# A change to a kernel

A Trainium2 kernel in Tile for eight cores. Each change is traced through the code before it is run; then its result is given, and at the end why.

## The inputs

From the reference program:

~~~python
kernel_name = 'mk_adaln_d1_jaxref_r2_014875'
~~~

The reference program's inputs, by name, type and shape, before any split over the cores:

~~~text
L0_attn_x: bfloat16 [8, 1024, 512]
L0_attn_ln_w: bfloat16 [2, 512]
L0_attn_ln_b: bfloat16 [2, 512]
L0_attn_in_proj_w: bfloat16 [2, 2192, 512]
L0_attn_conv_w: bfloat16 [2, 1152, 4]
L0_attn_conv_b: bfloat16 [2, 1152]
L0_attn_dt_bias: bfloat16 [2, 16]
L0_attn_A_log: bfloat16 [2, 16]
L0_attn_D: bfloat16 [2, 16]
L0_attn_rms_w: bfloat16 [2, 1024]
L0_attn_out_proj_w: bfloat16 [2, 512, 1024]
L0_ffn_W_r: bfloat16 [512, 512]
L0_ffn_W_k: bfloat16 [512, 512]
L0_ffn_W_v: bfloat16 [512, 512]
L0_ffn_mu_r: bfloat16 [512]
L0_ffn_mu_k: bfloat16 [512]
L0_c: bfloat16 [8, 512]
L0_wmod: bfloat16 [512, 3072]
~~~

## The kernel

This version passes the check below. Lines that stand in the diff are not repeated here, as marked.

~~~python
import concourse.bass as bass
import concourse.tile as tile
from concourse import mybir
from concourse.masks import make_identity, make_upper_triangular
from concourse.kernels.custom_comms.mesh import tile_mesh_allgather_device
F32 = mybir.dt.float32
I32 = mybir.dt.int32
BF = mybir.dt.bfloat16
ACT = mybir.ActivationFunctionType
OP = mybir.AluOpType
D = 512
DI = 1024
NH = 16
# ... lines 14 to 23 stand in the diff
def input_shard_spec():
    b = ("core_a", "core_b", "hbm")
    return {"L0_attn_x": (b, None, None), "L0_c": (b, None)}
def kernel(tc, ins, outs):
    nc = tc.nc
    out = outs[0]
    x_in = ins["L0_attn_x"]
    v, s, g, t = nc.vector, nc.scalar, nc.gpsimd, nc.tensor
    with (
# ... lines 33 to 64 stand in the diff
            woT.append(const.tile([128, 8, D], BF, name=f"woT{l}"))
        nc.sync.dma_start_transpose(out=winT[0][:], in_=ins["L0_attn_in_proj_w"][0])
        nc.sync.dma_start_transpose(out=woT[0][:], in_=ins["L0_attn_out_proj_w"][0])
        nc.sync.dma_start_transpose(out=winT[1][:], in_=ins["L0_attn_in_proj_w"][1])
        nc.sync.dma_start_transpose(out=woT[1][:], in_=ins["L0_attn_out_proj_w"][1])
        wf = {}
# ... lines 71 to 209 stand in the diff
                v.tensor_tensor(out=o[:], in0=sg[:], in1=ab[:], op=OP.mult)
                return o
            late["ga"] = gate(2, 1.0)
            late["gb"] = gate(5, 0.5)
            ps = B()
            for j in range(8):
                if j % 4 == 0:
# ... lines 217 to 223 stand in the diff
            late["sbc"] = sbc
        def fold_rms(l):
# ... lines 226 to 282 stand in the diff
            y0 = sm("y0")
            v.tensor_scalar(out=y0[:], in0=u[:], scalar1=-0.30685282, scalar2=1.0, op0=OP.mult, op1=OP.add)
            v.tensor_tensor(out=y0[:], in0=y0[:], in1=u[:], op=OP.mult)
            E0 = sm("E0")
            s.activation(E0[:], y0[:], ACT.Exp)
            den, num = sm("den"), sm("num")
            v.scalar_tensor_tensor(out=den[:], in0=u[:], scalar=1.0, in1=E0[:], op0=OP.add, op1=OP.add)
            v.scalar_tensor_tensor(out=num[:], in0=u[:], scalar=1.0, in1=E0[:], op0=OP.add, op1=OP.subtract)
            v.reciprocal(out=den[:], in_=den[:])
            v.tensor_tensor(out=num[:], in0=num[:], in1=den[:], op=OP.mult)
            v.scalar_tensor_tensor(out=y0[:], in0=num[:], scalar=2.0, in1=y0[:], op0=OP.mult, op1=OP.add)
# ... lines 294 to 300 stand in the diff
            E1 = sm("E0")
            s.activation(E1[:], ld[:], ACT.Exp)
            den, num = sm("den"), sm("num")
            v.tensor_tensor(out=den[:], in0=dt[:], in1=E1[:], op=OP.add)
            v.tensor_tensor(out=num[:], in0=dt[:], in1=E1[:], op=OP.subtract)
# ... lines 306 to 414 stand in the diff
                    pbt = B((128, 128), BF)
                    t.transpose(pbt[:], BC[:, sl], ident[:])
                    Bt = Btt[ci]
                    v.tensor_copy(out=Bt[:, 64:128], in_=pbt[:, 0:HD])
                    pst = B()
                    t.matmul(pst[:], Bt[:, 64:192], xw[:, 0:8, :].rearrange("p h d -> p (h d)"), start=True, stop=False)
                    t.matmul(pst[:], Bt[:, 0:128], xw[:, 8:16, :].rearrange("p h d -> p (h d)"), start=False, stop=True)
                    if c == 0:
                        Sf = const.tile([128, 512], F32, name=f"S{l}")
                        v.tensor_copy(out=Sf[:], in_=pst[:])
                    else:
# ... lines 426 to 456 stand in the diff
                pyt = B((128, 8, 128), BF)
                for k in range(8):
                    t.transpose(pyt[:, k, :], sz[:, k * 128:(k + 1) * 128], ident[:])
                yT = G2([128, 8, 128])
                v.tensor_copy(out=yT[:], in_=pyt[:])
                po = B()
                for k in range(8):
                    t.matmul(po[:], yT[:, k, :], woT[l][:, k, :], start=k == 0, stop=k == 7)
# ... lines 465 to 519 stand in the diff
                g.tensor_tensor(out=o[:], in0=rv[:], in1=x1[j][:], op=OP.add)
# ... lines 521 to 526 stand in the diff
                ffn(st - 2)
            if 0 <= st - 1 < NB:
                mamba(1, st - 1)
# ... lines 530 to 534 stand in the diff
~~~

## The check

Each version is built for the chip and then run in the instruction-level simulator with its race detector on. The run must end, and the outputs must be finite and agree with the reference within bounds. A version can fail by a data race, a semaphore race, a deadlock, NaN or inf, wrong values, a read of memory that it has not written, or a refusal by the build. The simulator fills memory that was never written with NaN and refuses most reads of bytes that still belong to an earlier tile. Tile gives a tile its slot at its first write; tiles of one tag take their slots in the order in which the code first writes them, while other ready work may be reordered; a deadlock over slots is found when the kernel is built. The race detector takes semaphore waits and drains, with what follows from them, as order. Queue order serves between TensorE's matmuls and transposes, except in the row-tile case below; on another engine it does not order a compute instruction's write after an earlier compute instruction's read, whatever the distance. It also counts as data races, when nothing orders them, two engines on one PSUM bank and 32-partition quadrant, reads included; two matmuls from different row tiles of one tiling mode into one bank and quadrant; and two Pool instructions in which different Q7 cores both read or both write the same 16 partitions, the cores being counted from each operand's start partition. A wait on an engine's compute instruction covers its earlier compute instructions. Most reads of SBUF or PSUM bytes last written under another tensor's name are refused, padding included.

## Change 1, to the kernel above

~~~diff
--- before.py
+++ after.py
@@ -14,10 +14,10 @@
 HD = 64
 DP = 2192
 L = 1024
-BT = 256
-NB = L // BT
-NCH = BT // 128
-N = NCH * NH
+BLOCKS = [2, 2, 2, 2]
+NB = len(BLOCKS)
+NCH = max(BLOCKS)
+BT = NCH * 128
 EPS = 1e-5
 LN2 = 0.6931471805599453
 GROUPS = [list(range(8))]
@@ -33,32 +33,51 @@
         tc.sbuf_pool(name="const", bufs=1) as const,
         tc.sbuf_pool(name="work", bufs=2) as work,
         tc.sbuf_pool(name="small", bufs=2) as small,
-        tc.psum_pool(name="psA", bufs=2) as psA,
-        tc.psum_pool(name="psB", bufs=4) as psB,
+        tc.psum_pool(name="psB", bufs=8) as psB,
         tc.tile_pool(name="dram", bufs=3, space=bass.MemoryType.DRAM) as dram,
     ):
-        def A():
-            return psA.tile([128, 1024], F32, name="A")
         def B(shape=(128, 512), dt=F32):
             return psB.tile(list(shape), dt, name="B")
         def G2(shape, dt=BF):
-            return work.tile(list(shape), dt, name="g2", bufs=11)
-        c_col = const.tile([128, 4], BF, name="c_col")
-        nc.sync.dma_start(out=c_col[:], in_=ins["L0_c"][0, :].rearrange("(k p) -> p k", p=128),
-                          allow_slow_non_contiguous=True)
+            return work.tile(list(shape), dt, name="g2", bufs=9)
+        def F2(shape, dt=BF):
+            return work.tile(list(shape), dt, name="f2", bufs=8)
+        def TH():
+            return work.tile([128, 512], BF, name="th", bufs=4)
+        vrow = const.tile([128, 128], BF, name="vrow")
+        v.memset(vrow[:], 0.0)
+        wrow = const.tile([32, 512], BF, name="wrow")
+        v.memset(wrow[:], 0.0)
+        rows = ((0, ins["L0_c"][:, :].rearrange("o (k p) -> (o k) p", p=128)),
+                (4, ins["L0_attn_ln_w"][:, :].rearrange("l (k p) -> (l k) p", p=128)),
+                (12, ins["L0_attn_ln_b"][:, :].rearrange("l (k p) -> (l k) p", p=128)),
+                (20, ins["L0_attn_rms_w"][:, :].rearrange("l (k p) -> (l k) p", p=128)),
+                (36, ins["L0_ffn_mu_r"][:].rearrange("(k p) -> k p", p=128)),
+                (40, ins["L0_ffn_mu_k"][:].rearrange("(k p) -> k p", p=128)))
+        for r0, ap in rows:
+            nc.scalar.dma_start(out=vrow[r0:r0 + ap.shape[0]], in_=ap)
         wm_view = ins["L0_wmod"][:, :].rearrange("(k p) n -> p k n", p=128)
         def load_wmod(i):
             res = []
             for q in range(2):
-                w = G2([128, 2, 512])
+                w = F2([128, 2, 512])
                 nc.scalar.dma_start(out=w[:], in_=wm_view[:, 2 * q:2 * q + 2, i * 512:(i + 1) * 512])
                 res += [w[:, 0, :], w[:, 1, :]]
             return res
         def load_x(c):
             xt = work.tile([128, D], BF, name="xt")
-            nc.scalar.dma_start(out=xt[:], in_=x_in[0, c * 128:(c + 1) * 128, :])
+            nc.sync.dma_start(out=xt[:], in_=x_in[0, c * 128:(c + 1) * 128, :])
             return xt
         wm_pre = {1: load_wmod(1), 0: load_wmod(0)}
+        x_pre = {c: load_x(c) for c in range(2)}
+        nc.scalar.dma_start(out=wrow[0:18], in_=ins["L0_attn_conv_w"][:, :, :].rearrange("l (f p) q -> (l f) (p q)", p=128))
+        rb = const.tile([128, 3, 2, NH], BF, name="rb")
+        for i, n in enumerate(("dt_bias", "A_log", "D")):
+            nc.scalar.dma_start(out=rb[:, i], in_=ins[f"L0_attn_{n}"][:, :].unsqueeze(0).to_broadcast([128, 2, NH]))
+        crow = const.tile([128, 1152], BF, name="crow")
+        v.memset(crow[:], 0.0)
+        for l in range(2):
+            nc.scalar.dma_start(out=crow[32 * l:32 * l + 1], in_=ins["L0_attn_conv_b"][l].unsqueeze(0))
         winT, woT = [], []
         for l in range(2):
             winT.append(const.tile([128, 4, DP], BF, name=f"winT{l}"))
@@ -71,139 +90,131 @@
         for n in "rkv":
             wf[n] = const.tile([128, 4, D], BF, name=f"w{n}T")
             nc.sync.dma_start_transpose(out=wf[n][:], in_=ins[f"L0_ffn_W_{n}"][:, :])
-        def col(name, ap, k):
-            ti = small.tile([128, k], BF, name="colb")
-            nc.gpsimd.dma_start(out=ti[:], in_=ap.rearrange("(k p) -> p k", p=128), allow_slow_non_contiguous=True)
-            f = const.tile([128, k], F32, name=name)
-            v.tensor_copy(out=f[:], in_=ti[:])
-            return f
-        def row_bcast(name, ap, n):
-            ti = const.tile([128, n], BF, name=name)
-            nc.gpsimd.dma_start(out=ti[:], in_=ap.unsqueeze(0).to_broadcast([128, n]))
-            return ti
         ident = const.tile([128, 128], BF, name="ident")
         make_identity(nc, ident[:])
+        pv0 = B((128, 128), BF)
+        t.transpose(pv0[:], vrow[:], ident[:])
+        vcol = const.tile([128, 44], F32, name="vcol")
+        v.tensor_copy(out=vcol[:], in_=pv0[:, 0:44])
+        c_col = vcol[:, 0:4]
+        lnw = [vcol[:, 4:8], vcol[:, 8:12]]
+        lnb = [vcol[:, 12:16], vcol[:, 16:20]]
+        rmsw = [vcol[:, 20:28], vcol[:, 28:36]]
+        mur, muk = vcol[:, 36:40], vcol[:, 40:44]
+        mhalf = const.tile([128, 1], F32, name="mhalf")
+        g.memset(mhalf[:], -0.5)
+        cf = small.tile([128, 4], F32, name="cf")
+        th0 = small.tile([128, 4], F32, name="cth")
+        s.activation(th0[:], c_col, ACT.Tanh, scale=0.5)
+        v.tensor_scalar(out=cf[:], in0=c_col, scalar1=0.5, scalar2=None, op0=OP.mult)
+        csf = const.tile([128, 4], F32, name="csf")
+        v.scalar_tensor_tensor(out=csf[:], in0=th0[:], scalar=1.0, in1=cf[:], op0=OP.add, op1=OP.mult)
+        cs = const.tile([128, 3, 4], BF, name="cs")
+        for i in range(3):
+            v.tensor_copy(out=cs[:, i], in_=csf[:])
+            if i < 2:
+                v.tensor_tensor(out=csf[:], in0=csf[:], in1=cs[:, i], op=OP.subtract)
+        csb = const.tile([128, 12, 128], BF, name="csb")
+        v.tensor_copy(out=csb[:], in_=cs[:].rearrange("p i k -> p (i k)").unsqueeze(2).to_broadcast([128, 12, 128]))
+        def mod_row(i):
+            w = wm_pre.pop(i, None) or load_wmod(i)
+            ps = B()
+            for q in range(3):
+                for k in range(4):
+                    t.matmul(ps[:], csb[:, 4 * q + k, :], w[k], start=q + k == 0, stop=q + k == 5)
+            return ps
+        ca1 = const.tile([128, D], BF, name="ca1")
+        v.tensor_scalar(out=ca1[:], in0=mod_row(1)[:], scalar1=1.0, scalar2=None, op0=OP.add)
+        sa = const.tile([128, D], BF, name="sa")
+        v.tensor_copy(out=sa[:], in_=mod_row(0)[:])
         U = const.tile([128, 128], F32, name="U")
         make_upper_triangular(nc, U[:], 1.0, True)
         ones = const.tile([128, 128], F32, name="ones")
-        g.memset(ones[:], 1.0)
-        mhalf = const.tile([128, 1], F32, name="mhalf")
-        g.memset(mhalf[:], -0.5)
-        crow = const.tile([128, 1152], BF, name="crow")
-        v.memset(crow[:], 0.0)
+        v.memset(ones[:], 1.0)
+        Lt, Rt, C0t, C1t, Btt, Pt, Ft = [], [], [], [], [], [], []
+        for i in range(3):
+            lt = const.tile([99, NCH, 2, 128], BF, name=f"Lt{i}")
+            if i == 0:
+                v.memset(lt[:], 0.0)
+                for q in range(2):
+                    sl = lt[0:96, :, q, 64 * q:64 * q + 64]
+                    g.affine_select(out=sl, in_=sl, compare_op=OP.is_ge, fill=-1e9, base=-32,
+                                    pattern=[[0, NCH], [-1, 64]], channel_multiplier=1)
+                v.memset(lt[0:32], 0.0)
+                v.memset(lt[96:99], 1.0)
+                for q, fill in enumerate((0.0, -1e9)):
+                    sl = lt[96:99, :, :, 64 * q:64 * q + 64].rearrange("p c q s -> p (c q) s")
+                    g.affine_select(out=sl, in_=sl, compare_op=OP.is_ge, fill=fill, base=1,
+                                    pattern=[[0, 2 * NCH], [0, 64]], channel_multiplier=-1)
+            else:
+                v.tensor_copy(out=lt[:], in_=Lt[0][:])
+            Lt.append(lt)
+            c0 = const.tile([128, BT], BF, name=f"C0{i}")
+            c1 = const.tile([128, BT], BF, name=f"C1{i}")
+            v.memset(c0[64:128], 0.0)
+            v.memset(c1[0:64], 0.0)
+            C0t.append(c0)
+            C1t.append(c1)
+            Ft.append(const.tile([96, NCH, 128], BF, name=f"Ft{i}"))
+        for i in range(2):
+            rt = const.tile([99, NH, 128], BF, name=f"Rt{i}")
+            if i == 0:
+                v.memset(rt[:], 0.0)
+                r2 = rt[0:96].rearrange("p h (q t) -> p (h q) t", q=2)
+                g.affine_select(out=r2, in_=r2, compare_op=OP.not_equal, fill=1.0, base=-32,
+                                pattern=[[0, 2 * NH], [-1, 64]], channel_multiplier=1)
+                for p0 in (0, -16):
+                    g.affine_select(out=rt[0:32], in_=rt[0:32], compare_op=OP.not_equal, fill=-1.0, base=p0,
+                                    pattern=[[-1, NH], [0, 128]], channel_multiplier=1)
+                v.memset(rt[96:99, :, 0:64], 1.0)
+            else:
+                v.tensor_copy(out=rt[:], in_=Rt[0][:])
+            Rt.append(rt)
+            bt = const.tile([128, 192], BF, name=f"Bt{i}")
+            v.memset(bt[:], 0.0)
+            Btt.append(bt)
+            pt = const.tile([128, NCH, 4, 32], BF, name=f"Pt{i}")
+            v.memset(pt[:], 0.0)
+            Pt.append(pt)
         hot = []
         for l in range(2):
             o = const.tile([128, BT], BF, name=f"hot{l}")
             v.memset(o[:], 0.0)
             v.memset(o[32 * l:32 * l + 1], 1.0)
             hot.append(o)
-        lnw, lnb, rmsw, dtb, negA, diag, DI_ = [], [], [], [], [], [], []
-        for l in range(2):
-            lnw.append(col(f"lnw{l}", ins["L0_attn_ln_w"][l], 4))
-            lnb.append(col(f"lnb{l}", ins["L0_attn_ln_b"][l], 4))
-            dtb.append(row_bcast(f"dtb{l}", ins["L0_attn_dt_bias"][l], NH))
-            al = row_bcast(f"al{l}", ins["L0_attn_A_log"][l], NH)
+        pw0 = B((128, 4, 32), BF)
+        wr = wrow[:].rearrange("r (p q) -> r q p", q=4)
+        for q in range(4):
+            t.transpose(pw0[:, q, :], wr[:, q, :], ident[0:32, 0:32])
+        cw = const.tile([128, 18, 4], BF, name="cw")
+        v.tensor_scalar(out=cw[:], in0=pw0[:, :, 0:18].rearrange("p q f -> p f q"), scalar1=0.5, scalar2=None, op0=OP.mult)
+        dtb, negA, diag, DI_ = [], [], [], []
+        def layer_consts(l):
+            dtb.append(rb[:, 0, l])
             na = const.tile([128, NH], F32, name=f"negA{l}")
-            s.activation(na[:], al[:], ACT.Exp)
+            s.activation(na[:], rb[:, 1, l], ACT.Exp)
             v.tensor_scalar(out=na[:], in0=na[:], scalar1=-1.0, scalar2=None, op0=OP.mult)
             negA.append(na)
-            cw = small.tile([128, 9, 4], BF, name="cw")
-            nc.gpsimd.dma_start(out=cw[:], in_=ins["L0_attn_conv_w"][l].rearrange("(k p) q -> p k q", p=128))
-            v.tensor_scalar(out=cw[:], in0=cw[:], scalar1=0.5, scalar2=None, op0=OP.mult)
+            cr = crow[32 * l:32 * l + 1]
+            v.tensor_scalar(out=cr, in0=cr, scalar1=0.5, scalar2=None, op0=OP.mult)
             dg = const.tile([128, 36, 128], BF, name=f"diag{l}")
-            v.tensor_tensor(out=dg[:], in0=ident[:].unsqueeze(1).to_broadcast([128, 36, 128]),
-                            in1=cw[:].rearrange("p a b -> p (a b)").unsqueeze(2).to_broadcast([128, 36, 128]), op=OP.mult)
+            wq = cw[:, 9 * l:9 * l + 9].rearrange("p f q -> p (f q)")
+            for a, b in ((32, 36), (0, 16), (16, 32)):
+                v.tensor_tensor(out=dg[:, a:b], in0=ident[:].unsqueeze(1).to_broadcast([128, b - a, 128]),
+                                in1=wq[:, a:b].unsqueeze(2).to_broadcast([128, b - a, 128]), op=OP.mult)
             diag.append(dg)
-            cr = crow[32 * l:32 * l + 1]
-            nc.gpsimd.dma_start(out=cr, in_=ins["L0_attn_conv_b"][l].unsqueeze(0))
-            v.tensor_scalar(out=cr, in0=cr, scalar1=0.5, scalar2=None, op0=OP.mult)
-            dd = row_bcast(f"dd{l}", ins["L0_attn_D"][l], NH)
             di = const.tile([128, NH, 128], BF, name=f"DI{l}")
             v.tensor_tensor(out=di[:], in0=ident[:].unsqueeze(1).to_broadcast([128, NH, 128]),
-                            in1=dd[:].unsqueeze(2).to_broadcast([128, NH, 128]), op=OP.mult)
+                            in1=rb[:, 2, l].unsqueeze(2).to_broadcast([128, NH, 128]), op=OP.mult)
             DI_.append(di)
-            rmsw.append(col(f"rmsw{l}", ins["L0_attn_rms_w"][l], 8))
-        mur = col("mur", ins["L0_ffn_mu_r"][:], 4)
-        muk = col("muk", ins["L0_ffn_mu_k"][:], 4)
-        Lt, Rt, Mt, C0t, C1t, Btt, Pt, Ft = [], [], [], [], [], [], [], []
-        for i in range(2):
-            lt = const.tile([100, NCH, 128], BF, name=f"Lt{i}")
-            g.memset(lt[:], 0.0)
-            l4 = lt[:].rearrange("p c (q s) -> p c q s", q=2)
-            for p0, j0 in ((0, 1 - 16), (32, 17 - 16), (64, 33)):
-                for c in range(NCH):
-                    for q in range(2):
-                        g.affine_select(out=lt[p0:p0 + 32, c, 64 * q:64 * q + 64], in_=lt[p0:p0 + 32, c, 64 * q:64 * q + 64],
-                                        compare_op=OP.is_gt, fill=-1e9, base=j0, pattern=[[-1, 64]], channel_multiplier=1)
-            g.memset(lt[0:16], 0.0)
-            g.memset(lt[32:48], 0.0)
-            g.memset(lt[96:100], 1.0)
-            g.affine_select(out=lt[96:100, :, 0:64], in_=lt[96:100, :, 0:64], compare_op=OP.is_ge, fill=0.0, base=1,
-                            pattern=[[0, NCH], [0, 64]], channel_multiplier=-1)
-            g.affine_select(out=lt[96:100, :, 64:128], in_=lt[96:100, :, 64:128], compare_op=OP.is_ge, fill=0.0, base=-2,
-                            pattern=[[0, NCH], [0, 64]], channel_multiplier=1)
-            Lt.append(lt)
-            rt = const.tile([100, NH, 2, HD], BF, name=f"Rt{i}")
-            g.memset(rt[:], 0.0)
-            for p0, j0 in ((0, 1 - 16), (32, 17 - 16), (64, 33)):
-                g.affine_select(out=rt[p0:p0 + 32, :, 0, :], in_=rt[p0:p0 + 32, :, 0, :], compare_op=OP.not_equal, fill=1.0,
-                                base=j0 - 1, pattern=[[0, NH], [-1, HD]], channel_multiplier=1)
-            for p0 in (0, 32):
-                g.memset(rt[p0:p0 + 16], 0.0)
-                g.affine_select(out=rt[p0:p0 + 16].rearrange("p h q t -> p h (q t)"), in_=rt[p0:p0 + 16].rearrange("p h q t -> p h (q t)"), compare_op=OP.not_equal, fill=-1.0, base=0,
-                                pattern=[[1, NH], [0, 2 * HD]], channel_multiplier=-1)
-            Rt.append(rt)
-            m = const.tile([128, NH, 128], BF, name=f"Mt{i}")
-            g.memset(m[64:128, :, 0:64], 0.0)
-            Mt.append(m)
-            c0 = const.tile([128, BT], BF, name=f"C0{i}")
-            c1 = const.tile([128, BT], BF, name=f"C1{i}")
-            g.memset(c0[64:128], 0.0)
-            g.memset(c1[0:64], 0.0)
-            C0t.append(c0)
-            C1t.append(c1)
-            bt = const.tile([128, 192], BF, name=f"Bt{i}")
-            g.memset(bt[:], 0.0)
-            Btt.append(bt)
-            pt = const.tile([128, NCH, 4, 32], BF, name=f"Pt{i}")
-            g.memset(pt[:], 0.0)
-            Pt.append(pt)
-            Ft.append(const.tile([112, NCH, 128], BF, name=f"Ft{i}"))
-        cf = small.tile([128, 4], F32, name="cf")
-        th = small.tile([128, 4], F32, name="cth")
-        s.activation(th[:], c_col[:], ACT.Tanh, scale=0.5)
-        v.tensor_scalar(out=cf[:], in0=c_col[:], scalar1=0.5, scalar2=None, op0=OP.mult)
-        csf = const.tile([128, 4], F32, name="csf")
-        v.scalar_tensor_tensor(out=csf[:], in0=th[:], scalar=1.0, in1=cf[:], op0=OP.add, op1=OP.mult)
-        cs, csb = [], []
-        for i in range(3):
-            part = const.tile([128, 4], BF, name=f"cs{i}")
-            v.tensor_copy(out=part[:], in_=csf[:])
-            if i < 2:
-                v.tensor_tensor(out=csf[:], in0=csf[:], in1=part[:], op=OP.subtract)
-            pb = G2([128, 4, 128])
-            v.tensor_copy(out=pb[:], in_=part[:].unsqueeze(2).to_broadcast([128, 4, 128]))
-            cs.append(part)
-            csb.append(pb)
-        def mod_row(i):
-            w = wm_pre.pop(i, None) or load_wmod(i)
-            ps = B()
-            for q in range(3):
-                for k in range(4):
-                    t.matmul(ps[:], csb[q][:, k, :], w[k], start=q + k == 0, stop=q + k == 5)
-            return ps
-        ca1 = const.tile([128, D], BF, name="ca1")
-        v.tensor_scalar(out=ca1[:], in0=mod_row(1)[:], scalar1=1.0, scalar2=None, op0=OP.add)
-        sa = const.tile([128, D], BF, name="sa")
-        v.tensor_copy(out=sa[:], in_=mod_row(0)[:])
         late = {}
         def late_mod():
             def gate(i, mul):
                 ps = mod_row(i)
-                sg = G2([128, D], F32)
+                sg = F2([128, D], F32)
                 v.tensor_scalar(out=sg[:], in0=ps[:], scalar1=0.0, scalar2=2.0 * mul, op0=OP.is_ge, op1=OP.mult)
                 v.tensor_scalar(out=sg[:], in0=sg[:], scalar1=-mul, scalar2=None, op0=OP.add)
-                ab = G2([128, D], F32)
+                ab = F2([128, D], F32)
                 s.activation(ab[:], ps[:], ACT.Abs)
                 v.tensor_scalar(out=ab[:], in0=ab[:], scalar1=0.25, scalar2=None, op0=OP.max)
                 o = const.tile([128, D], BF, name=f"gate{i}")
@@ -217,7 +228,7 @@
                     w = load_wmod(3 + j // 4)
                 for k in range(4):
                     c0 = j % 4 * 128
-                    t.matmul(ps[:, j:j + 1], w[k][:, c0:c0 + 128], cs[0][:, k:k + 1], start=k == 0, stop=k == 3)
+                    t.matmul(ps[:, j:j + 1], w[k][:, c0:c0 + 128], cs[:, 0, k:k + 1], start=k == 0, stop=k == 3)
             sbc = const.tile([128, 8], F32, name="sbc")
             v.tensor_copy(out=sbc[:], in_=ps[:, 0:8])
             v.tensor_scalar(out=sbc[:, 4:8], in0=sbc[:, 4:8], scalar1=1.0, scalar2=None, op0=OP.add)
@@ -226,57 +237,66 @@
             for k in range(8):
                 v.tensor_scalar(out=woT[l][:, k, :], in0=woT[l][:, k, :], scalar1=rmsw[l][:, k:k + 1], scalar2=None,
                                 op0=OP.mult)
-        def layernorm(src, dst):
-            st = small.tile([128, 6], F32, name="st", bufs=3)
+        def stats(src):
+            st = small.tile([128, 6], F32, name="st", bufs=4)
             v.bn_stats(out=st[:], in_=src)
-            mv = small.tile([128, 2], F32, name="mv", bufs=3)
+            mv = small.tile([128, 2], F32, name="mv", bufs=4)
             v.bn_aggr(out=mv[:], in_=st[:])
-            rs = small.tile([128, 1], F32, name="rs", bufs=3)
+            rs = small.tile([128, 1], F32, name="rs", bufs=4)
             g.tensor_scalar(out=rs[:], in0=mv[:, 1:2], scalar1=EPS, scalar2=None, op0=OP.add)
             g.tensor_tensor(out=rs[:], in0=rs[:], in1=mhalf[:], op=OP.pow)
+            return mv, rs
+        def layernorm(src, dst):
+            mv, rs = stats(src)
             v.tensor_scalar(out=dst, in0=src, scalar1=mv[:, 0:1], scalar2=rs[:], op0=OP.subtract, op1=OP.mult)
         hres = [const.tile([128, D], BF, name=f"h{c}") for c in range(8)]
         state = [[None, None], [None, None]]
         rawprev = [None, None]
         seq = [0]
+        cseq = [0]
         def make_h0(c):
-            h0 = G2([128, D], F32)
-            layernorm(load_x(c)[:], h0[:])
-            g.tensor_tensor(out=h0[:], in0=h0[:], in1=ca1[:], op=OP.mult)
-            g.tensor_tensor(out=hres[c][:], in0=h0[:], in1=sa[:], op=OP.add)
+            xt = x_pre.pop(c, None) or load_x(c)
+            mv, rs = stats(xt[:])
+            h0 = F2([128, D], F32)
+            v.scalar_tensor_tensor(out=h0[:], in0=xt[:], scalar=mv[:, 0:1], in1=ca1[:], op0=OP.subtract, op1=OP.mult)
+            v.scalar_tensor_tensor(out=hres[c][:], in0=h0[:], scalar=rs[:], in1=sa[:], op0=OP.mult, op1=OP.add)
         def transposed(srcs, wcol, bcol, dst, off):
-            ps = B((128, 4, BT), BF)
+            n = len(srcs) * 128
+            ps = B((128, 4, n), BF)
             for j, src in enumerate(srcs):
                 for k in range(4):
                     t.transpose(ps[:, k, j * 128:(j + 1) * 128], src[:, k * 128:(k + 1) * 128], ident[:])
             for k in range(4):
-                s.activation(dst[:, k, off:off + BT], ps[:, k, :], ACT.Identity, scale=wcol[:, k:k + 1],
+                s.activation(dst[:, k, off:off + n], ps[:, k, :], ACT.Identity, scale=wcol[:, k:k + 1],
                              bias=bcol[:, k:k + 1])
         def mamba(l, b):
             W = winT[l]
-            c_first = b * NCH
-            bi = seq[0] % 2
+            c_first = sum(BLOCKS[:b])
+            nch = BLOCKS[b]
+            bt_ = nch * 128
+            bi = seq[0] % 3
+            pi_ = seq[0] % 2
             seq[0] += 1
             hn = []
-            for j in range(NCH):
+            for j in range(nch):
                 c = c_first + j
                 if l == 0:
                     make_h0(c)
-                n = work.tile([128, D], BF, name="hn", bufs=2)
+                n = work.tile([128, D], BF, name="hn", bufs=3)
                 layernorm(hres[c][:], n[:])
                 hn.append(n)
-            hT = work.tile([128, 4, BT], BF, name="hT", bufs=2)
+            hT = work.tile([128, 4, bt_], BF, name="hT", bufs=3)
             transposed(hn, lnw[l], lnb[l], hT, 0)
-            pdt = B((128, NCH, NH))
-            for j in range(NCH):
+            pdt = B((128, nch, NH))
+            for j in range(nch):
                 for k in range(4):
                     t.matmul(pdt[:, j, :], hT[:, k, j * 128:(j + 1) * 128], W[:, k, 2176:2192], start=k == 0, stop=k == 3)
-            def sm(name, n=N):
-                return small.tile([128, n], F32, name=name)
+            def sm(name):
+                return small.tile([128, nch * NH], F32, name=name)
             def r3(ap):
-                return ap.rearrange("p (c h) -> p c h", c=NCH)
+                return ap.rearrange("p (c h) -> p c h", c=nch)
             X = sm("X")
-            v.tensor_tensor(out=r3(X[:]), in0=pdt[:], in1=dtb[l][:].unsqueeze(1).to_broadcast([128, NCH, NH]), op=OP.add)
+            v.tensor_tensor(out=r3(X[:]), in0=pdt[:], in1=dtb[l].unsqueeze(1).to_broadcast([128, nch, NH]), op=OP.add)
             u = sm("u")
             v.scalar_tensor_tensor(out=u[:], in0=X[:], scalar=-1.0, in1=X[:], op0=OP.mult, op1=OP.min)
             s.activation(u[:], u[:], ACT.Exp)
@@ -294,7 +314,7 @@
             dt = sm("dt")
             v.scalar_tensor_tensor(out=dt[:], in0=X[:], scalar=0.0, in1=y0[:], op0=OP.max, op1=OP.add)
             a = sm("a")
-            v.tensor_tensor(out=r3(a[:]), in0=r3(dt[:]), in1=negA[l][:].unsqueeze(1).to_broadcast([128, NCH, NH]), op=OP.mult)
+            v.tensor_tensor(out=r3(a[:]), in0=r3(dt[:]), in1=negA[l][:].unsqueeze(1).to_broadcast([128, nch, NH]), op=OP.mult)
             ld = sm("ld")
             v.tensor_scalar(out=ld[:], in0=dt[:].bitcast(I32), scalar1=LN2 / 2 ** 23, scalar2=-(127 - 0.043) * LN2,
                             op0=OP.mult, op1=OP.add)
@@ -306,109 +326,97 @@
             v.reciprocal(out=den[:], in_=den[:])
             v.tensor_tensor(out=num[:], in0=num[:], in1=den[:], op=OP.mult)
             v.scalar_tensor_tensor(out=ld[:], in0=num[:], scalar=2.0, in1=ld[:], op0=OP.mult, op1=OP.add)
-            pc = B((128, 2, NCH, NH))
+            pc = B((128, 2, nch, NH))
             t.matmul(pc[:, 0], U[:], r3(a[:]), start=True, stop=True)
             t.matmul(pc[:, 1], ones[:], r3(a[:]), start=True, stop=True)
-            e = small.tile([128, NCH, NH], F32, name="e")
+            e = small.tile([128, nch, NH], F32, name="e", bufs=3)
             s.activation(e[:], pc[:, 0], ACT.Exp)
-            dend = small.tile([128, NCH, 8], F32, name="dend")
+            dend = small.tile([128, nch, 8], F32, name="dend", bufs=3)
             s.activation(dend[0:64], pc[0:64, 1, :, 0:8], ACT.Exp)
             s.activation(dend[64:128], pc[64:128, 1, :, 8:16], ACT.Exp)
             cc = sm("cc")
             v.tensor_tensor(out=r3(cc[:]), in0=pc[:, 0], in1=r3(ld[:]), op=OP.subtract)
-            P_ = Pt[bi]
+            P_ = Pt[pi_][:, 0:nch]
             v.tensor_copy(out=P_[:, :, 0, 0:NH], in_=r3(cc[:]))
-            v.tensor_tensor(out=P_[:, :, 1, 0:NH], in0=r3(cc[:]), in1=P_[:, :, 0, 0:NH], op=OP.subtract)
+            v.tensor_tensor(out=P_[:, :, 0, NH:32], in0=r3(cc[:]), in1=P_[:, :, 0, 0:NH], op=OP.subtract)
             v.tensor_copy(out=P_[:, :, 2, 0:NH], in_=pc[:, 0])
-            v.tensor_tensor(out=P_[:, :, 3, 0:NH], in0=pc[:, 0], in1=P_[:, :, 2, 0:NH], op=OP.subtract)
-            wv = small.tile([128, NCH, NH], F32, name="wv")
+            v.tensor_tensor(out=P_[:, :, 2, NH:32], in0=pc[:, 0], in1=P_[:, :, 2, 0:NH], op=OP.subtract)
+            wv = small.tile([128, nch, NH], F32, name="wv", bufs=3)
             v.tensor_tensor(out=wv[:], in0=pc[:, 1], in1=r3(cc[:]), op=OP.subtract)
             s.activation(wv[:], wv[:], ACT.Exp)
-            pT = B((128, NCH, 128), BF)
-            for j in range(NCH):
+            pT = B((128, nch, 128), BF)
+            for j in range(nch):
                 t.transpose(pT[:, j, :], P_[:, j].rearrange("p q h -> p (q h)"), ident[:])
             Lc, Fc = Lt[bi], Ft[bi]
-            v.tensor_copy(out=Lc[0:16], in_=pT[0:16])
-            v.tensor_copy(out=Lc[32:48], in_=pT[32:48])
-            v.tensor_copy(out=Fc[64:112], in_=pT[64:112])
-            raw = work.tile([128, 9, 3 + BT], BF, name=f"raw{l}")
-            if b == 0:
+            v.tensor_copy(out=Lc[0:32, 0:nch], in_=pT[0:32].unsqueeze(2).to_broadcast([32, nch, 2, 128]))
+            v.tensor_copy(out=Fc[64:96, 0:nch], in_=pT[64:96])
+            raw = work.tile([128, 9, 3 + BT], BF, name="raw", bufs=3)
+            if rawprev[l] is None:
                 g.memset(raw[:, :, 0:3], 0.0)
             else:
-                g.tensor_copy(out=raw[:, :, 0:3], in_=rawprev[l][:, :, BT:BT + 3])
-            rawprev[l] = raw
+                rp, o = rawprev[l]
+                g.tensor_copy(out=raw[:, :, 0:3], in_=rp[:, :, o:o + 3])
+            rawprev[l] = (raw, bt_)
             for f0 in (8, 0, 2, 4, 6):
                 nf = 1 if f0 == 8 else 2
-                ps = B((128, nf, BT))
+                ps = B((128, nf, bt_))
                 for f in range(nf):
                     for k in range(4):
                         o = DI + (f0 + f) * 128
                         t.matmul(ps[:, f, :], W[:, k, o:o + 128], hT[:, k, :], start=k == 0, stop=k == 3)
-                s.copy(out=raw[:, f0:f0 + nf, 3:], in_=ps[:])
-            pb = B((128, BT))
-            t.matmul(pb[:], crow[:, 1024:1152], hot[l][:], start=True, stop=False)
+                s.copy(out=raw[:, f0:f0 + nf, 3:3 + bt_], in_=ps[:])
+            pb = B((128, bt_))
+            t.matmul(pb[:], crow[:, 1024:1152], hot[l][:, 0:bt_], start=True, stop=False)
             for k in range(4):
-                t.matmul(pb[:], diag[l][:, 32 + k, :], raw[:, 8, k:k + BT], start=False, stop=k == 3)
-            tb = work.tile([128, BT], BF, name="tb")
+                t.matmul(pb[:], diag[l][:, 32 + k, :], raw[:, 8, k:k + bt_], start=False, stop=k == 3)
+            tb = work.tile([128, bt_], BF, name="tb", bufs=1)
             s.activation(tb[:], pb[:], ACT.Tanh)
-            BC = work.tile([128, BT], BF, name="BC")
+            BC = work.tile([128, bt_], BF, name="BC", bufs=3)
             v.scalar_tensor_tensor(out=BC[:], in0=tb[:], scalar=1.0, in1=pb[:], op0=OP.add, op1=OP.mult)
             C0, C1 = C0t[bi], C1t[bi]
-            nc.sync.dma_start(out=C0[0:64], in_=BC[64:128])
-            g.tensor_copy(out=C1[64:128], in_=BC[64:128])
-            for j in range(NCH):
+            nc.sync.dma_start(out=C0[0:64, 0:bt_], in_=BC[64:128])
+            g.tensor_copy(out=C1[64:128, 0:bt_], in_=BC[64:128])
+            for j in range(nch):
                 c = c_first + j
-                ci = j % 2
+                ci = cseq[0] % 2
+                cseq[0] += 1
                 sl = slice(j * 128, (j + 1) * 128)
                 Rc = Rt[ci]
-                for q in range(2):
-                    src = Fc[64 + 32 * q:80 + 32 * q, j, :]
-                    nc.sync.dma_start(out=Rc[96 + q:97 + q].rearrange("o h q t -> o h (q t)"), in_=src)
-                    nc.sync.dma_start(out=Rc[98 + q:99 + q, :, 0, :], in_=src[:, 64:128])
-                px = A()
-                for n in range(2):
-                    t.matmul(px[:, n * 512:(n + 1) * 512], hot[l][:, 0:128], crow[:, n * 512:(n + 1) * 512],
-                             start=True, stop=False)
-                    for f in range(4 * n, 4 * n + 4):
-                        for k in range(4):
-                            t.matmul(px[:, f * 128:(f + 1) * 128], raw[:, f, j * 128 + k:j * 128 + k + 128],
-                                     diag[l][:, f * 4 + k, :], start=False, stop=(k == 3 and f % 4 == 3))
-                tx = G2([128, DI])
-                s.activation(tx[:], px[:], ACT.Tanh)
+                nc.sync.dma_start(out=Rc[96:98].rearrange("o h t -> o (h t)"), in_=Fc[64:96, j, :])
                 xs = work.tile([128, NH, HD], BF, name="xs", bufs=3)
                 xs2 = xs[:].rearrange("p h d -> p (h d)")
-                v.scalar_tensor_tensor(out=xs2, in0=tx[:], scalar=1.0, in1=px[:], op0=OP.add, op1=OP.mult)
+                for n in range(2):
+                    px = B()
+                    t.matmul(px[:], hot[l][:, 0:128], crow[:, n * 512:(n + 1) * 512], start=True, stop=False)
+                    for f in range(4):
+                        for k in range(4):
+                            t.matmul(px[:, f * 128:(f + 1) * 128], raw[:, 4 * n + f, j * 128 + k:j * 128 + k + 128],
+                                     diag[l][:, (4 * n + f) * 4 + k, :], start=False, stop=(k == 3 and f == 3))
+                    tx = TH()
+                    s.activation(tx[:], px[:], ACT.Tanh)
+                    v.scalar_tensor_tensor(out=xs2[:, n * 512:(n + 1) * 512], in0=tx[:], scalar=1.0, in1=px[:], op0=OP.add, op1=OP.mult)
                 pg = B((128, 128))
                 t.matmul(pg[:], BC[:, sl], C0[:, sl], start=True, stop=True)
                 G = work.tile([128, 128], BF, name="G")
                 s.copy(out=G[:], in_=pg[:])
-                M = Mt[ci]
-                E1 = G2([128, NH, HD])
-                pe = A()
+                M = []
                 for n in range(2):
-                    t.matmul(pe[:, n * 512:(n + 1) * 512].rearrange("p (h t) -> p h t", h=8), Lc[:, j, :], Rc[:, 8 * n:8 * n + 8, 0, :],
-                             start=True, stop=True)
-                s.activation(E1[:].rearrange("p h t -> p (h t)"), pe[:], ACT.Exp)
-                pe2 = A()
-                for n in range(2):
-                    t.matmul(pe2[:, n * 512:(n + 1) * 512].rearrange("p (h t) -> p h t", h=8), Lc[:, j, :], Rc[:, 8 * n:8 * n + 8, 1, :],
-                             start=True, stop=True)
-                s.activation(M[0:64, :, 64:128], pe2[0:64].rearrange("p (h t) -> p h t", h=NH), ACT.Exp)
-                v.tensor_tensor(out=M[0:64, :, 0:64], in0=E1[0:64], in1=G[0:64, 0:64].unsqueeze(1).to_broadcast([64, NH, 64]),
-                                op=OP.mult)
-                v.tensor_tensor(out=M[64:128, :, 64:128], in0=E1[64:128],
-                                in1=G[64:128, 64:128].unsqueeze(1).to_broadcast([64, NH, 64]), op=OP.mult)
-                v.tensor_tensor(out=M[0:64, :, 64:128], in0=M[0:64, :, 64:128],
-                                in1=G[0:64, 64:128].unsqueeze(1).to_broadcast([64, NH, 64]), op=OP.mult)
+                    m = G2([128, 8, 128])
+                    for q in range(2):
+                        pe = B((128, 8, 64))
+                        t.matmul(pe[:], Lc[:, j, q, :], Rc[:, 8 * n:8 * n + 8, 64 * q:64 * q + 64], start=True, stop=True)
+                        s.activation(m[:, :, 64 * q:64 * q + 64], pe[:], ACT.Exp)
+                    v.tensor_tensor(out=m[:], in0=m[:], in1=G[:].unsqueeze(1).to_broadcast([128, 8, 128]), op=OP.mult)
+                    M.append(m)
                 Sf, Sb = state[l]
                 t1 = None
                 if c > 0:
-                    pi = A()
-                    t.matmul(pi[:, 0:512], C0[:, sl], Sb[:], start=True, stop=True)
-                    t.matmul(pi[:, 512:1024], C1[:, sl], Sb[:], start=True, stop=True)
                     t1 = G2([128, NH, HD])
-                    v.tensor_tensor(out=t1[:], in0=pi[:].rearrange("p (h d) -> p h d", h=NH),
-                                    in1=e[:, j, :].unsqueeze(2).to_broadcast([128, NH, HD]), op=OP.mult)
+                    for n, Cn in enumerate((C0, C1)):
+                        pi = B((128, 8, HD))
+                        t.matmul(pi[:].rearrange("p h d -> p (h d)"), Cn[:, sl], Sb[:], start=True, stop=True)
+                        v.tensor_tensor(out=t1[:, 8 * n:8 * n + 8], in0=pi[:],
+                                        in1=e[:, j, 8 * n:8 * n + 8].unsqueeze(2).to_broadcast([128, 8, HD]), op=OP.mult)
                 if c < 7:
                     xw = G2([128, NH, HD])
                     g.tensor_tensor(out=xw[:], in0=xs[:], in1=wv[:, j, :].unsqueeze(2).to_broadcast([128, NH, HD]), op=OP.mult)
@@ -426,31 +434,29 @@
                         g.tensor_tensor(out=Sf[:].rearrange("p (h d) -> p h d", h=8), in0=Sf[:].rearrange("p (h d) -> p h d", h=8),
                                         in1=dend[:, j, :].unsqueeze(2).to_broadcast([128, 8, HD]), op=OP.mult)
                         v.tensor_tensor(out=Sf[:], in0=Sf[:], in1=pst[:], op=OP.add)
-                    Sb = work.tile([128, 512], BF, name=f"Sb{l}")
+                    Sb = work.tile([128, 512], BF, name="Sb", bufs=3)
                     s.copy(out=Sb[:], in_=Sf[:])
                     state[l] = [Sf, Sb]
-                pz = A()
+                sz = work.tile([128, DI], BF, name="sz", bufs=3)
                 for n in range(2):
+                    pz = B()
                     for k in range(4):
-                        t.matmul(pz[:, n * 512:(n + 1) * 512], hT[:, k, sl], W[:, k, n * 512:(n + 1) * 512],
-                                 start=k == 0, stop=k == 3)
-                tz = G2([128, DI])
-                s.activation(tz[:], pz[:], ACT.Tanh, scale=0.5)
-                sz = work.tile([128, DI], BF, name="sz", bufs=2)
-                v.scalar_tensor_tensor(out=sz[:], in0=tz[:], scalar=1.0, in1=pz[:], op0=OP.add, op1=OP.mult)
-                py = A()
+                        t.matmul(pz[:], hT[:, k, sl], W[:, k, n * 512:(n + 1) * 512], start=k == 0, stop=k == 3)
+                    tz = TH()
+                    s.activation(tz[:], pz[:], ACT.Tanh, scale=0.5)
+                    v.scalar_tensor_tensor(out=sz[:, n * 512:(n + 1) * 512], in0=tz[:], scalar=1.0, in1=pz[:], op0=OP.add, op1=OP.mult)
                 for n in range(2):
-                    hs = range(8 * n, 8 * n + 8)
-                    for h in hs:
-                        t.matmul(py[:, h * HD:(h + 1) * HD], DI_[l][:, h, :], xs[:, h, :], start=h % 8 == 0, stop=False)
+                    py = B()
+                    for h in range(8):
+                        t.matmul(py[:, h * HD:(h + 1) * HD], DI_[l][:, 8 * n + h, :], xs[:, 8 * n + h, :], start=h == 0, stop=False)
                     if t1 is not None:
-                        t.matmul(py[:, n * 512:(n + 1) * 512], ident[:], t1[:, 8 * n:8 * n + 8, :].rearrange("p h d -> p (h d)"),
-                                 start=False, stop=False)
-                    for h in hs:
-                        t.matmul(py[:, h * HD:(h + 1) * HD], M[:, h, :], xs[:, h, :], start=False, stop=h % 8 == 7)
-                v.tensor_tensor(out=sz[:], in0=py[:], in1=sz[:], op=OP.mult)
+                        t.matmul(py[:], ident[:], t1[:, 8 * n:8 * n + 8, :].rearrange("p h d -> p (h d)"), start=False, stop=False)
+                    for h in range(8):
+                        t.matmul(py[:, h * HD:(h + 1) * HD], M[n][:, h, :], xs[:, 8 * n + h, :], start=False, stop=h == 7)
+                    hs = slice(n * 512, (n + 1) * 512)
+                    v.tensor_tensor(out=sz[:, hs], in0=py[:], in1=sz[:, hs], op=OP.mult)
                 sq = G2([128, DI])
-                ss = small.tile([128, 1], F32, name="ss")
+                ss = small.tile([128, 1], F32, name="ss", bufs=3)
                 s.activation(sq[:], sz[:], ACT.Square, accum_out=ss[:])
                 g.tensor_scalar(out=ss[:], in0=ss[:], scalar1=1.0 / DI, scalar2=4 * EPS, op0=OP.mult, op1=OP.add)
                 g.tensor_tensor(out=ss[:], in0=ss[:], in1=mhalf[:], op=OP.pow)
@@ -465,55 +471,59 @@
                 v.scalar_tensor_tensor(out=hres[c][:], in0=po[:], scalar=ss[:], in1=hres[c][:], op0=OP.mult, op1=OP.add)
         fprev = [None]
         def ffn(b):
+            nch = BLOCKS[b]
+            bt_ = nch * 128
+            c_first = sum(BLOCKS[:b])
             hn, x1 = [], []
-            for j in range(NCH):
-                c = b * NCH + j
-                h = G2([128, D], F32)
+            for j in range(nch):
+                c = c_first + j
+                h = F2([128, D], F32)
                 x1.append(h)
                 g.tensor_tensor(out=h[:], in0=hres[c][:], in1=late["ga"][:], op=OP.mult)
                 g.tensor_tensor(out=h[:], in0=h[:], in1=load_x(c)[:], op=OP.add)
-                n = work.tile([128, D], BF, name="hn", bufs=2)
+                n = work.tile([128, D], BF, name="hn", bufs=3)
                 layernorm(h[:], n[:])
                 hn.append(n)
-            fT = work.tile([128, 4, 2 + BT], BF, name="fT")
-            if b == 0:
+            fT = work.tile([128, 4, 2 + bt_], BF, name="fT")
+            if fprev[0] is None:
                 g.memset(fT[:, :, 0:2], 0.0)
             else:
-                g.tensor_copy(out=fT[:, :, 0:2], in_=fprev[0][:, :, BT:BT + 2])
-            fprev[0] = fT
+                fp, o = fprev[0]
+                g.tensor_copy(out=fT[:, :, 0:2], in_=fp[:, :, o:o + 2])
+            fprev[0] = (fT, bt_)
             sbc = late["sbc"]
             transposed(hn, sbc[:, 4:8], sbc[:, 0:4], fT, 2)
-            dl = G2([128, 4, BT])
-            g.tensor_tensor(out=dl[:], in0=fT[:, :, 2:2 + BT], in1=fT[:, :, 1:1 + BT], op=OP.subtract)
+            dl = F2([128, 4, bt_])
+            g.tensor_tensor(out=dl[:], in0=fT[:, :, 2:2 + bt_], in1=fT[:, :, 1:1 + bt_], op=OP.subtract)
             mix = []
-            for mu in (mur, muk):
-                m = G2([128, 4, BT])
-                for k in range(4):
-                    v.scalar_tensor_tensor(out=m[:, k, :], in0=dl[:, k, :], scalar=mu[:, k:k + 1], in1=fT[:, k, 1:1 + BT],
+            for mu in (muk, mur):
+                m = F2([128, 4, bt_])
+                for k in range(4):
+                    v.scalar_tensor_tensor(out=m[:, k, :], in0=dl[:, k, :], scalar=mu[:, k:k + 1], in1=fT[:, k, 1:1 + bt_],
                                            op0=OP.mult, op1=OP.add)
                 mix.append(m)
-            xr, xk = mix
-            ka = G2([128, 4, BT])
+            xk, xr = mix
+            ka = F2([128, 4, bt_])
             for m2 in range(2):
-                pk = B((128, 2, BT))
+                pk = B((128, 2, bt_))
                 for mm in range(2):
                     for k in range(4):
                         o = (m2 * 2 + mm) * 128
                         t.matmul(pk[:, mm, :], wf["k"][:, k, o:o + 128], xk[:, k, :], start=k == 0, stop=k == 3)
                 s.activation(ka[:, m2 * 2:m2 * 2 + 2, :], pk[:], ACT.Relu)
             g.tensor_tensor(out=ka[:], in0=ka[:], in1=ka[:], op=OP.mult)
-            for j in range(NCH):
-                c = b * NCH + j
+            for j in range(nch):
+                c = c_first + j
                 sl = slice(j * 128, (j + 1) * 128)
                 pr = B()
                 for k in range(4):
                     t.matmul(pr[:], xr[:, k, sl], wf["r"][:, k, :], start=k == 0, stop=k == 3)
-                tr = G2([128, D])
+                tr = TH()
                 s.activation(tr[:], pr[:], ACT.Tanh, scale=0.5)
                 pv = B()
                 for k in range(4):
                     t.matmul(pv[:], ka[:, k, sl], wf["v"][:, k, :], start=k == 0, stop=k == 3)
-                rv = G2([128, D], F32)
+                rv = F2([128, D], F32)
                 v.scalar_tensor_tensor(out=rv[:], in0=tr[:], scalar=1.0, in1=pv[:], op0=OP.add, op1=OP.mult)
                 g.tensor_tensor(out=rv[:], in0=rv[:], in1=late["gb"][:], op=OP.mult)
                 o = work.tile([128, D], BF, name="o")
@@ -521,6 +531,7 @@
                 allo = dram.tile([8, 128, D], BF, name="allo")
                 tile_mesh_allgather_device(tc, allo[:], o[:], "R P F -> S R P F", replica_groups=GROUPS)
                 nc.sync.dma_start(out=out[:, c * 128:(c + 1) * 128, :], in_=allo[:])
+        layer_consts(0)
         fold_rms(0)
         for st in range(NB + 2):
             if 0 <= st - 2 < NB:
@@ -530,5 +541,6 @@
             if st < NB:
                 mamba(0, st)
             if st == 0:
+                layer_consts(1)
                 fold_rms(1)
                 late_mod()
~~~

### Trace

1. Hunks in order.
   - Constants: `BLOCKS = [2, 2, 2, 2]`, so `NB`=4, `NCH`=2, `BT`=256 as before.
   - Pools: `psA` goes and `psB` becomes 8 slots. New tags `f2` (8) and `th` (4); `g2` drops to 9.
   - Loads: `vrow`, `wrow`, `rb` and `crow` are filled by scalar-queue DMAs. `x_pre` preloads two `xt`. Every printed `nc.gpsimd.dma_start` is removed.
   - Setup: `vcol` and `cw` come through transposes. `cs`/`csb` are merged. `Lt` [99,2,2,128], `Ft`, `C0`/`C1` have three copies; `Rt`, `Bt`, `Pt` two; `Mt` goes. `layer_consts(l)` is new.
   - mamba: per-block sizes, `cseq`, packed `P_`, one DMA for `Rc` rows 96-97, one-bank PSUM tiles, shared tags `raw` and `Sb`.
   - ffn: `F2`/`TH` tiles, `mix` order swapped.
   - Main loop: `layer_consts(0)` before it, `layer_consts(1)` at st 0.

2. Do the packed vector rows agree with the slices? `c` fills rows 0-3, ln_w 4-11, ln_b 12-19, rms_w 20-35, mu_r 36-39, mu_k 40-43. `vcol` holds 44 columns with the same cuts. `v.memset(vrow[:], 0.0)` writes the remaining rows before the transpose reads all 128. `wrow[0:18]` has 2·9 rows of 128·4 elements; rows 18-31 are zeroed, and each `pw0[:, q, :]` is a [32,128] input transposed to [128,32], even and unit step. All four share one row tile, so no row-tile conflict arises.

3. Is the new mask right? Rows 32-95 of `lt` keep 0 where p-32 ≥ s and hold -1e9 otherwise. `rt` has 1 at p-32 = t. The product is -1e9 for s > t within the half. Row 98 of `lt` is 0 for s<64 and -1e9 for s≥64; row 98 of `rt` is 1 for t<64 and 0 after. For q=0 the second half of s is therefore masked; for q=1 the first half of s is open and the second half is triangular. That is causal, and `Exp` gives 0 at masked places. No overflow comes from a forbidden pair.

4. Do the decay rows meet? `P_` columns 0-15 hold cc high, 16-31 cc low, 64-79 the cumulative high, 80-95 its low. `pT` rows 0-31 go to `Lc[0:32]`; `rt` carries -1 at p=h and at p-16=h. `Fc[64:96]` is 32 rows of 128, and the DMA destination is two rows of 2048; rows 0-15 of the source fill partition 96, rows 16-31 partition 97. Counts are 4096 on both sides. `Lt` rows 96-97 are 1, so each score is cumulative(t) minus cc(s). Column groups 1 and 3 of `P_` stay at the setup's zero, so the full transpose reads written bytes.

5. Is every operand legal for its engine? Partition starts of the compute operands are 0, 32, 64 and 96. The Pool selects work in SBUF only. `px`, `pz`, `pi`, `py` each meet one SBUF operand on VectorE; no VectorE instruction gets two PSUM tensors. PSUM reads of bf16 (`pv0`, `pw0`, `pT`) are allowed by the Trainium skill, at element alignment. Every `B()` tile is at most 2048 bytes: (128,8,64) F32 is 2048, (128,4,256) bf16 is 2048. Eight slots are eight banks.

6. Does a shared tag overwrite or deadlock? `raw`, 3 slots: order l0b0, l1b0, l0b1, l1b1. When l0b1 is first written, l0b0 and l1b0 are live, three in all; l1b1 then takes the slot of l0b0, already copied. `Sb`, 3 slots: while mamba(1) runs, layer 0's last `Sb` is live. Chunk 0 reads P and writes Q; chunk 1 reads Q and writes R into P's slot. Three suffice. At c=7 no `Sb` is written. `f2` in ffn: x1 twice, `dl`, two mixes, `ka`, one `rv` is seven; the second `rv` takes the eighth. `g2` per chunk: two `m`, `t1`, `xw`, `sq`, `yT`, six of nine. `tb` with one slot is read by the next VectorE instruction, then freed. Each demand is met in program order.

7. Could accumulation groups clash? `py` opens with `start=h == 0`, which clears the whole bank's bits; later heads overwrite clear columns, then `ident` and `M[n]` add. `px` starts with the bias over all 512 columns. In `pdt`, j=1's start clears j=0's bits only after j=0 has finished. By the Trainium skill's zero-region rule the sums hold.

8. Does late setup break order? `layer_consts(1)` scales `crow[32:33]` after mamba(0,0); until then row 32 meets `hot[0]` row 32, which is 0. `diag[1]` exists before mamba(1,0) at st 1. `late` is set at st 0 and ffn first runs at st 2.

9. Is there room? Const, in bytes: weights 63744, `diag` 18432, `DI` 8192, `hres` 8192, `Rt` 8192, `S` 4096, `csb` 3072, `Lt` 3072, `C0`/`C1` 3072, `Ft` 1536, others about 12576; near 134176. Work: g2 18432, f2 16384, th 4096, raw 14016, hT 6144, xs 6144, sz 6144, fT 4160, hn 3072, Sb 3072, xt 2048, o 2048, BC 1536, tb 512, G 512; 88320. Small about 4128. Total near 226624, against 229376 active bytes. The earlier version sums to about 210.9 thousand, under about 208 KiB.

10. Which limit applies? The Trainium skill gives 224 KiB active, less a 16 KiB SWDGE descriptor carveout. With the carveout the new total is over by about 13.6 thousand bytes; without it about 2.7 thousand remain. The change removes all printed Pool-queue DMAs, the users of that ring, and grows by nearly 16 KiB. The line fixing the reservation is not printed, so this stays an open risk rather than a finding.

11. Weighing: data flow, mask, slot counts, PSUM banks and operand legality all close. The riskiest new access is the `Rc[96:98]` DMA feeding the 99-row matmul, closed by the equal 4096 elements and row order of `Fc[64:96, j, :]`. The only remaining threat is a build refusal over SBUF space. The forecast leans to a pass.

Verdict before the run: it passes the check (chance of passing: 66 in 100).

### Result

The version was refused by the build.

~~~text
ValueError: Not enough space for pool "work" with 86.25 kb per partition, max_allocated=0 in MemoryType.SB. There was 76.8125 kb per partition left
Pool allocated at kernel.py:41
~~~

## Trying a fix

Steps 9 and 10 found this fault and left it as a risk: the carveout does apply. The message's 86.25 kb is step 9's 88320 bytes for work; 76.8125 kb left is 78656, so const takes 134176 of about 208 KiB. Adding about 4128 for small, allocated after work, at least 13792 bytes must go, from the work depths the change set.

~~~diff
--- before.py
+++ after.py
@@ -40,9 +40,9 @@
             return psB.tile(list(shape), dt, name="B")
         def G2(shape, dt=BF):
-            return work.tile(list(shape), dt, name="g2", bufs=9)
+            return work.tile(list(shape), dt, name="g2", bufs=6)
         def F2(shape, dt=BF):
-            return work.tile(list(shape), dt, name="f2", bufs=8)
+            return work.tile(list(shape), dt, name="f2", bufs=7)
         def TH():
-            return work.tile([128, 512], BF, name="th", bufs=4)
+            return work.tile([128, 512], BF, name="th", bufs=2)
         vrow = const.tile([128, 128], BF, name="vrow")
         v.memset(vrow[:], 0.0)
@@ -283,8 +283,8 @@
                 if l == 0:
                     make_h0(c)
-                n = work.tile([128, D], BF, name="hn", bufs=3)
+                n = work.tile([128, D], BF, name="hn", bufs=2)
                 layernorm(hres[c][:], n[:])
                 hn.append(n)
-            hT = work.tile([128, 4, bt_], BF, name="hT", bufs=3)
+            hT = work.tile([128, 4, bt_], BF, name="hT", bufs=2)
             transposed(hn, lnw[l], lnb[l], hT, 0)
             pdt = B((128, nch, NH))
@@ -372,5 +372,5 @@
             tb = work.tile([128, bt_], BF, name="tb", bufs=1)
             s.activation(tb[:], pb[:], ACT.Tanh)
-            BC = work.tile([128, bt_], BF, name="BC", bufs=3)
+            BC = work.tile([128, bt_], BF, name="BC", bufs=2)
             v.scalar_tensor_tensor(out=BC[:], in0=tb[:], scalar=1.0, in1=pb[:], op0=OP.add, op1=OP.mult)
             C0, C1 = C0t[bi], C1t[bi]
@@ -438,5 +438,5 @@
                     s.copy(out=Sb[:], in_=Sf[:])
                     state[l] = [Sf, Sb]
-                sz = work.tile([128, DI], BF, name="sz", bufs=3)
+                sz = work.tile([128, DI], BF, name="sz", bufs=2)
                 for n in range(2):
                     pz = B()
@@ -482,5 +482,5 @@
                 g.tensor_tensor(out=h[:], in0=hres[c][:], in1=late["ga"][:], op=OP.mult)
                 g.tensor_tensor(out=h[:], in0=h[:], in1=load_x(c)[:], op=OP.add)
-                n = work.tile([128, D], BF, name="hn", bufs=3)
+                n = work.tile([128, D], BF, name="hn", bufs=2)
                 layernorm(h[:], n[:])
                 hn.append(n)
~~~

The cuts free 6144 in g2, 2048 each in f2, th, hT and sz, 1024 in hn and 512 in BC: 15872 bytes. Work becomes 72448 bytes, and small's 4128 leaves 2080 spare. A chunk writes at most six g2 tiles; an ffn block writes seven f2 tiles before the first x1 frees. The other tags keep two slots, so a slot deadlock is unlikely. The remaining risk is a race or value fault that the refusal hid. Chance of passing: 77 in 100.

The patched version passed the check.

The run confirms that the cut `work` pool and `small` now fit beside `const`; the patched version was not run on a chip. It cures the fault with smaller `bufs` alone and writes no semaphore or wait into the code; with fewer slots, Tile may hold a tile's first write until an earlier tile of its tag is released. It gives up the third slots of `hn`, `hT`, `BC` and `sz`, and slots of `g2`, `f2` and `th`, so less overlap is allowed. No cut was tested alone. The third `Lt`, `Ft`, `C0` and `C1` copies, 2560 bytes, were another place to save.

## Why change 1 failed

The rule is that all SBUF pools open at the same time must together fit what the allocator may place in a partition. The Trainium skill's SBUF page gives 224 KiB active less 16 KiB of DMA-descriptor scratch, about 208 KiB. The 76.8125 kb left in the message fits this limit with step 9's `const` sum and does not fit the full 224 KiB, although the printed Pool-issued DMAs are gone. By step 9's sum the pools before the change took about 210.9 thousand bytes, some 2 thousand under that limit, so every net growth beyond this had to be paid for elsewhere.

On a chip. The build refuses this version, so no program exists and nothing reaches a chip.

The trace in hindsight. Step 9 added well: its `work` sum is exact, and its `const` sum fits the message. Step 10 went wrong. It computed that with the carveout the total is "over by about 13.6 thousand bytes", then called this "an open risk rather than a finding" because the line fixing the reservation is not printed and the change removes the printed `nc.gpsimd.dma_start` lines.

Nothing supported the idea that the reservation goes with those lines: the Trainium skill's SBUF page attaches no such condition to it. The trace's own sum for the passing kernel, about 210.9 thousand bytes, also fitted the smaller limit. Step 11 therefore leant to a pass against its own arithmetic.

Step 6's slot counts were not at fault. Its six `g2` tiles per chunk left three of nine slots as spare depth, and the patched version runs with `bufs=6` there and `bufs=7` for `f2`.

To carry over. When a change adds pool tags and slots in a kernel already near full, add every SBUF pool open at the same time in bytes against the about 208 KiB per partition left after the DMA scratch. Do not hand the scratch back because the change removes the printed Pool-issued DMAs.
